# A change to a kernel

A Trainium2 kernel in raw Bass. Each change is traced through the code before it is run; then its result is given, and at the end why.

## The inputs

From the reference program:

~~~python
kernel_name = 'mk_prb_d2_jaxref_r8_0c3c84'
~~~

The reference program's inputs, by name, type and shape:

~~~text
L0_attn_x: float32 [8, 512, 128]
L0_attn_Q: float32 [64, 128, 16]
L0_attn_K: float32 [64, 128, 16]
L0_attn_V: float32 [64, 128, 16]
L0_attn_W: float32 [128, 64, 16]
L0_ffn_router_weight: float32 [32, 128]
L0_ffn_e_score_bias: float32 [32]
L0_ffn_gate_up_proj: float32 [32, 128, 128]
L0_ffn_down_proj: float32 [32, 128, 64]
L0_ffn_shared_gate_w: float32 [128, 128]
L0_ffn_shared_up_w: float32 [128, 128]
L0_ffn_shared_down_w: float32 [128, 128]
L1_attn_norm_w: float32 [128]
L1_attn_Wq: float32 [128, 128]
L1_attn_Wk: float32 [128, 64]
L1_attn_Wv: float32 [128, 64]
L1_attn_Wo: float32 [128, 128]
L1_attn_gate: float32 []
L1_attn_log_temperature: float32 []
L1_ffn_qweights: int32 [6, 128, 128]
L1_ffn_scales: float32 [6, 128, 8]
L1_ffn_biases: float32 [6, 128]
L1_ffn_lora_a: float32 [6, 32, 128]
L1_ffn_lora_b: float32 [6, 128, 32]
L1_ffn_ln_gamma: float32 [3, 128]
L1_ffn_ln_beta: float32 [3, 128]
~~~

## The kernel

This version passes the check below. Parts that the changes do not touch are left out, as marked.

~~~python
from contextlib import ExitStack
import concourse.bass as bass
from concourse import mybir
F32 = mybir.dt.float32
F32R = mybir.dt.float32r
BF16 = mybir.dt.bfloat16
I32 = mybir.dt.int32
U32 = mybir.dt.uint32
ACT = mybir.ActivationFunctionType
ALU = mybir.AluOpType
AX = mybir.AxisListType.X
P = 128
B, T, D = 8, 512, 128
# ... lines 14 to 16 left out
E, I, TOPK = 32, 64, 6
# ... lines 18 to 32 left out
G = 4
# ... lines 34 to 41 left out
TURNS = 5
VHALVES = H0 * DQ // 512
FILLS = TILES * VHALVES
RROWS = 3
# ... lines 46 to 62 left out
def build(nc, a, out_dram):
    with ExitStack() as ctx:
# ... lines 65 to 68 left out
        x_all = sb("x_all", [P, B, TILES, D])
# ... lines 70 to 122 left out
        rrow = sb("rrow", [P, RROWS, T])
# ... lines 124 to 140 left out
        acc_cols = rrow[:, 2, :]
        spread = crow[:, 0, :].rearrange("p (t d) -> p t d", d=D)
# ... lines 143 to 162 left out
        flat_rrow = rrow[:, :, :].rearrange("p n t -> p (n t)")
# ... lines 164 to 176 left out
        kn1 = [rows(room[g][:, 6 * T:7 * T]) for g in range(G)]
        y1t = [room[g][:, 7 * T:8 * T] for g in range(G)]
        QK = (H1 + KV1) * HD1
        sq1 = [rows(room[g][:, 6 * T:6 * T + TILES * QK]) for g in range(G)]
        psum = ctx.enter_context(nc.psum_tensor("psum", [P, 8, 512], F32))
        bank = [psum[:, i, :] for i in range(8)]
        TURN_BANK0 = [7, 2, 3, 5, 4]
        TURN_BANK0_FIRST = [6, 2, 3, 5, 4]
        def turn_bank(n, s):
            return bank[(TURN_BANK0 if n % PAIRS else TURN_BANK0_FIRST)[s]]
        def turn_bank1(k, s):
            if k == 2 * B - 1:
# ... lines 189 to 196 stand in the diff
        WEIGHTS_BANK = bank[6]
        UNIT_BANKS = [bank[0:2], bank[2:4]]
        def qk_banks(n):
            if n < ROUNDS0 and n % PAIRS < 3:
                return [(bank[4], bank[5]), (bank[6], bank[5]), (bank[7], bank[6])][n % PAIRS]
            if n >= ROUNDS0 and (n - ROUNDS0) % G == 1:
                return bank[4], bank[5]
            return bank[6], bank[7]
        VALUE_BANKS = [6, 4, 5]
        VALUE_BANK_FIRST = [2, 3, 4, 5, 4, 7, 4, 7]
        def value_bank(b, f):
            return bank[VALUE_BANKS[f % 3]] if b else bank[VALUE_BANK_FIRST[f]]
# ... lines 209 to 218 left out
        def copied1(n):
            return ROUNDS0 + n - n // G
# ... lines 221 to 276 left out
        pt1_ready = [sem(f"pt1_ready{s}") for s in range(TURNS)]
        spread_ready = sem("spread_ready")
        sums_turned = sem("sums_turned")
        rrow_ready = sem("rrow_ready")
# ... lines 281 to 284 left out
        y_divided = sem("y_divided")
# ... lines 286 to 291 left out
        y_ready = sem("y_ready")
# ... lines 293 to 303 left out
        acc_turned = sem("acc_turned")
        acc_done = sem("acc_done")
        x1_ready = sem("x1_ready")
        rows_done = sem("rows_done")
        rows_ready = sem("rows_ready")
        x1_var_ready = sem("x1_var_ready")
# ... lines 310 to 345 left out
        GROUPS = B // G
# ... lines 347 to 376 left out
        def _(sp):
            def load_x(b):
                sp.dma_start(x_all[:, b, :, :], x_v[b, :, :, :]).then_inc(x_loaded[b], 16)
            wqkv_v = a["wqkv"].rearrange("p (a b n) -> p a b n", a=3, n=P)
            half = TILES // 2
            sp.dma_start(x_all[:, 0, 0:half, :], x_v[0, :, 0:half, :]).then_inc(x_half_loaded, 16)
            sp.dma_start(x_all[:, 0, half:TILES, :], x_v[0, :, half:TILES, :]).then_inc(x_loaded[0], 16)
# ... lines 384 to 407 left out
            def spread_sums0(b, p):
                n = b * PAIRS + p
                if n >= RROWS:
                    sp.wait_ge(y_divided, n - RROWS + 1)
                for h in range(2):
                    sp.dma_start(rrow[h * DQ:(h + 1) * DQ, n % RROWS, :], sums[b, p, h, :].partition_broadcast(DQ)).then_inc(rrow0_loaded[n % RROWS], 16)
            for b in range(B):
# ... lines 415 to 428 left out
                if b == B - 2:
                    sp.wait_ge(hm_ready, (B - 1) * (UNITS - 1))
                    sp.wait_ge(y_divided, (B - 1) * PAIRS)
# ... lines 432 to 434 left out
            for b in range(B - 1):
                sp.wait_ge(rows_ready, b + 1)
                sp.dma_start(out_v[b, :, :, :], x_all[:, b, :, :]).then_inc(stored, 16)
            for half in range(2):
                t = slice(*LAST_TILES[half])
                sp.wait_ge(rows_ready, B + half)
                sp.dma_start(out_v[B - 1, :, t, :], x_all[:, B - 1, t, :]).then_inc(stored, 16)
            sp.wait_ge(stored, 16 * (B + 1))
        @block.gpsimd
        def _(pool):
# ... lines 445 to 469 left out
            def spread_sums1(n):
                pool.wait_ge(rinv_ready, ROUNDS0 + 2 * n + 2)
                if n:
                    pool.wait_ge(sums_turned, n)
                heads = rinv1[:, :].rearrange("p (h t) -> p t h", h=H1)
                pool.tensor_copy(spread[:, :, :].rearrange("p t (h m) -> p t h m", h=H1),
                                 heads.unsqueeze(3).to_broadcast([P, TILES, H1, HD1])).then_inc(spread_ready, 1)
            def divide_pair(b, p):
                n = b * PAIRS + p
                pool.wait_ge(rrow0_loaded[n % RROWS], 32 * (n // RROWS + 1))
                pool.wait_ge(y_ready, n + 1)
                pool.tensor_tensor(yt[:, p, :], yt[:, p, :], rrow[:, n % RROWS, :], ALU.mult).then_inc(y_divided, 1)
# ... lines 482 to 499 left out
            def split_w_out0():
                pool.wait_ge(w_out0_hi_ready, 1)
                setup.step(pool.tensor_scalar(w_out0[:, :, :], w_out0[:, :, :], OUT0, None, ALU.mult))
# ... lines 503 to 522 left out
            def second_layer_weights():
# ... lines 524 to 526 left out
                setup.step(pool.tensor_scalar(wf, wf, 1.0 / 7.5, -1.0, ALU.mult, ALU.add))
                pool.wait_ge(v_done, B * FILLS)
                pool.tensor_tensor(lin, wf, qs, ALU.mult).then_inc(wf_ready, 1)
            def inv_sqrt1(b):
                s = slice(b * TILES, (b + 1) * TILES)
                pool.wait_ge(x1_var_ready, b + 1)
                setup.step(pool.tensor_tensor(rstd[:, s], var[:, s], mhalf[:, s], ALU.pow))
                pool.tensor_tensor(nmr[:, s], nmean[:, s], rstd[:, s], ALU.mult)
                setup.step(pool.tensor_tensor(rsmall[:, 1, s], rstd[:, s], rstd[:, s], ALU.mult))
                setup.step(pool.tensor_tensor(rsmall[:, 1, s], rsmall[:, 1, s], mv[:, s, 1], ALU.mult))
                setup.step(pool.tensor_scalar(rsmall[:, 1, s], rsmall[:, 1, s], EPS_RMS, None, ALU.add))
                pool.tensor_tensor(rsmall[:, 0, s], rsmall[:, 1, s], mhalf[:, s], ALU.pow).then_inc(x1_rstd_ready, 1)
# ... lines 539 to 551 left out
            for b in range(B):
# ... lines 553 to 557 left out
                if 0 < b < B - 1:
                    inv_sqrt1(b - 1)
# ... lines 560 to 563 left out
            for q in range(GROUPS):
                n0 = q * G
                def inv_sqrt(k, g):
# ... lines 567 to 569 left out
                    pool.tensor_tensor(nmr[:, s], nmean[:, s], rstd[:, s], ALU.mult).then_inc(nmr_ready, 1)
                def add_rows1(g):
                    pool.wait_ge(tr1_done[g], q + 1)
                    pool.tensor_tensor(xn1[g], xn1[g], x_all[:, n0 + g, :, :], ALU.add).then_inc(xr_ready[g], 1)
# ... lines 574 to 577 left out
                def norm_qk(g):
                    pool.wait_ge(rn1_ready, 2 * (n0 + g) + 2)
                    rn = rn1[:, g, :].rearrange("p (t h) -> p t h", t=TILES)
                    setup.step(pool.tensor_tensor(rn[:, :, 0:H1], rn[:, :, 0:H1], temp1[:, 1:2].unsqueeze(1).to_broadcast([P, TILES, H1]), ALU.mult))
                    qv = qkv1[g][:, :, 0:H1 * HD1].rearrange("p t (h d) -> p t h d", d=HD1)
                    kv = qkv1[g][:, :, H1 * HD1:QK].rearrange("p t (h d) -> p t h d", d=HD1)
                    pool.tensor_tensor(qv, qv, rn[:, :, 0:H1].unsqueeze(3).to_broadcast([P, TILES, H1, HD1]), ALU.mult)
                    kn_v = kn1[g].rearrange("p t (h r d) -> p t h r d", r=H1 // KV1, d=HD1)
                    for r in range(H1 // KV1):
                        last = pool.tensor_tensor(kn_v[:, :, :, r, :], kv,
                                                  rn[:, :, H1:H1 + KV1].unsqueeze(3).to_broadcast([P, TILES, KV1, HD1]), ALU.mult)
                    last.then_inc(qkn_ready, 1)
                def norm_rows1(g):
                    s = slice((n0 + G + g) * TILES, (n0 + G + g + 1) * TILES)
                    x = xn1[g]
                    pool.wait_ge(rows_ready, n0 + g + 1)
                    pool.wait_ge(x1_rstd_ready, n0 + G + g + 1)
                    setup.step(pool.tensor_tensor(x, x_all[:, n0 + G + g, :, :], mv[:, s, 0].unsqueeze(2).to_broadcast([P, TILES, D]), ALU.subtract))
                    pool.tensor_tensor(x, x, rstd[:, s].unsqueeze(2).to_broadcast([P, TILES, D]), ALU.mult).then_inc(row1_ready[g], 1)
# ... lines 597 to 617 left out
                norm_qk(0)
                inv_sqrt(1, 2)
                inv_sqrt(1, 3)
                inv_norms(1, 0)
                add_rows1(3)
                inv_sqrt(2, 0)
                inv_sqrt(2, 1)
                inv_sqrt(2, 2)
                inv_sqrt(2, 3)
                inv_norms(1, 1)
                norm_qk(1)
                for g in range(2, G):
# ... lines 630 to 643 stand in the diff
        def _(act):
            def load_table(func):
                act.activation(table_out[:, :], mhalf[:, 0:1], func)
            act.wait_ge(pool_setup, 1)
            load_table(ACT.Exp)
            def high_wqkv(i):
                ab, pairs = WQKV_PIECES[i]
                act.wait_ge(wqkv_loaded[i], 16)
                act.activation(wqkv_hi[:, ab, pairs, :], wqkv_raw[:, ab, pairs, :], ACT.Copy).then_inc(wqkv_hi_ready, 1)
            high_wqkv(0)
            for half in range(2):
                c = slice(half * T // 2, (half + 1) * T // 2)
                act.wait_ge(tr_done, half + 1)
                act.activation(xt_hi[:, 0, c], bank[4 + half][:, 0:T // 2], ACT.Copy).then_inc(xt_hi_ready, 1)
            act.wait_ge(router_loaded, 16)
            act.activation(rw_hi, rw_raw, ACT.Copy).then_inc(rw_hi_ready, 1)
            high_wqkv(1)
            high_wqkv(2)
            def split_gu(k):
                u = GU_PIECES[k]
                act.wait_ge(gu_loaded, 16)
                act.activation(gu_hi[:, u, :], gu_raw[:, u, :], ACT.Copy).then_inc(gu_hi_ready, 1)
            def second_layer_weights():
                act.wait_ge(w_loaded, W_LOADS)
                act.activation(wqkv1[:, :], wqkv1[:, :], ACT.Copy, scale=norm_w[:, 0:1])
                act.activation(wo1[:, :], wo1[:, :], ACT.Copy, scale=gate1[:, 0:1]).then_inc(act_setup, 1)
# ... lines 670 to 672 left out
            def copy_xt(b):
                act.wait_ge(tr_done, b + 2)
                act.activation(xt_hi[:, b % 2, :], bank[4], ACT.Copy).then_inc(xt_hi_ready, 1)
# ... lines 676 to 691 left out
            def take_values(b, fills):
                for f in fills:
                    t, half = f // VHALVES, f % VHALVES
                    act.wait_ge(v_done, b * FILLS + f + 1)
                    act.activation(v_all[:, t, half * 512:(half + 1) * 512], value_bank(b, f), ACT.Copy).then_inc(v_taken, 1)
            def round_q(n, scale):
                act.wait_ge(qk_done, n * 2 + 1)
                act.activation(qk_hi[:, n % 2, 0, :], qk_banks(n)[0], ACT.Copy, scale=scale).then_inc(qk_hi_ready, 1)
            def round_k(n):
                act.wait_ge(qk_done, n * 2 + 2)
                act.activation(qk_hi[:, n % 2, 1, :], qk_banks(n)[1], ACT.Copy).then_inc(qk_hi_ready, 1)
            def take_tile1(rnd):
                act.wait_ge(turned, turn_count(rnd, 4))
                act.activation(pt[:, :, 0:2, 1, :], turn_bank(rnd, 4).rearrange("p (h j q) -> p h j q", h=2, q=P), ACT.Copy).then_inc(pt4_ready, 1)
# ... lines 706 to 710 left out
                    act.wait_ge(rinv_ready, ROUNDS0 + k - 1)
                for t in CHUNKS[c]:
                    w, o, s = P * (t + 1), SCORE_COL[t], slice(h * TILES + t, h * TILES + t + 1)
                    last = act.activation(probs[:, h * HALF + PROB[t]:h * HALF + PROB[t] + w], bank[score_bank1(k, c) + h][:, o:o + w],
                                          ACT.Exp, bias=mneg[:, s], accum_out=rsum[:, k % 2, s])
                last.then_inc(exp1_done[c][h], 1)
            def take_tile1_1(k):
                act.wait_ge(turned1[4], k + 1)
                act.activation(turned_rows1(k)[:, :, 0:2, 1, :], turn_bank1(k, 4).rearrange("p (h j q) -> p h j q", h=2, q=P), ACT.Copy).then_inc(pt1_ready[4], 1)
            def take_turned1(k, s):
                act.wait_ge(turned1[s], k + 1)
                act.activation(turned_rows1(k)[:, s % 2, :, 3 - s // 2, :], turn_bank1(k, s).rearrange("p (j q) -> p j q", q=P), ACT.Copy).then_inc(pt1_ready[s], 1)
# ... lines 723 to 729 stand in the diff
            def copy_y(n):
                act.wait_ge(y_done, n + 1)
                act.activation(yt[:, n % PAIRS, :], bank[6], ACT.Copy).then_inc(y_ready, 1)
            def high_rows(b, p):
                act.wait_ge(y_divided, b * PAIRS + p + 1)
                act.activation(yt_hi[p], yt[:, p, :], ACT.Copy).then_inc(yt_hi_ready, 1)
            def high_part(n, u):
                if u:
                    act.wait_ge(hm_ready, n // UNITS * (UNITS - 1) + u)
                else:
                    act.wait_ge(su_done, n + 1)
                if u >= 3:
                    act.wait_ge(down_done, n - 2)
                act.activation(hm_hi[u % 3], sg[u % 3], ACT.Copy).then_inc(hi_ready, 1)
            def copy_acc(b):
                act.wait_ge(acc_done, b + 1)
                act.activation(acc_cols, ACC, ACT.Copy).then_inc(acc_copied, 1)
# ... lines 747 to 751 left out
            def copy_combt(b):
                act.wait_ge(combt_done, b + 1)
                act.activation(combt, WEIGHTS_BANK[:, 0:P], ACT.Copy).then_inc(combt_ready, 1)
            def first_layer(b):
# ... lines 756 to 763 left out
                for p in range(PAIRS):
# ... lines 765 to 772 left out
                    elif b:
# ... lines 774 to 785 left out
                    if b == 0 and p >= PAIRS - len(DOWN_PIECES):
                        u = DOWN_PIECES[p - PAIRS + len(DOWN_PIECES)]
                        act.wait_ge(w_loaded, W_LOADS)
                        act.activation(down_hi[:, u, :], down_raw[:, u, :], ACT.Copy).then_inc(down_hi_ready, 1)
                    if b == 0 and p < len(GU_PIECES):
                        split_gu(p)
                    if b == 0 and p == len(GU_PIECES):
                        act.wait_ge(w_loaded, W_LOADS)
                        act.activation(w_out0_hi[:, :, :], w_out0[:, :, :], ACT.Copy, scale=OUT0).then_inc(w_out0_hi_ready, 1)
# ... lines 795 to 820 left out
            def take_ht(q, g, first=0):
                act.wait_ge(tr1_done[g], q + 1)
                act.activation(ht[g], bank[first + g], ACT.Copy).then_inc(ht_ready[g], 1)
            def norm_rows1(n0, g):
                act.wait_ge(x1_rstd_ready, n0 + g + 1)
                for t in range(TILES):
                    k = (n0 + g) * TILES + t
                    last = act.activation(xn1[g][:, t, :], x_all[:, n0 + g, t, :], ACT.Identity, scale=rstd[:, k:k + 1], bias=nmr[:, k:k + 1])
# ... lines 829 to 841 left out
            for q in range(GROUPS):
                n0 = q * G
                def take_qkv1(g):
# ... lines 845 to 847 left out
                    for t in range(TILES):
                        k = (n0 + g) * TILES + t
                        last = act.activation(qkv1[g][:, t, :], o[:, t * QKV1:(t + 1) * QKV1], ACT.Copy, scale=rsmall[:, 0, k:k + 1])
# ... lines 851 to 902 left out
                def copy_y1(g):
                    act.wait_ge(y_done, ROUNDS0 + n0 + g + 1)
                    act.activation(y1t[g], bank[6], ACT.Copy).then_inc(y_ready, 1)
                exps1(2 * n0, 0, 0)
                exps1(2 * n0, 0, 1)
                round_q(ROUNDS0 + n0 + 1, 1.0)
                round_k(ROUNDS0 + n0 + 1)
                exps1(2 * n0, 1, 1)
                exps1(2 * n0, 1, 0)
                for g in range(G):
                    ka = 2 * (n0 + g)
# ... lines 914 to 921 stand in the diff
                        exps1(ka, 1, 1)
                        exps1(ka, 1, 0)
                        exps1(ka, 2, 0)
                        exps1(ka, 2, 1)
                    exps1(kb, 0, 1)
                    exps1(kb, 0, 0)
                    if g == 0:
                        take_turned1(ka, 1)
                        take_turned1(ka, 2)
                        exps1(ka, 2, 0)
# ... lines 932 to 944 stand in the diff
                        exps1(kb + 1, 0, 0)
                        exps1(kb + 1, 0, 1)
                    if g + 2 < G:
                        round_q(ROUNDS0 + n0 + g + 2, 1.0)
                if q + 1 < GROUPS:
                    load_table(ACT.Gelu)
                    take_ht(q + 1, 0)
                take_tile1_1(2 * (n0 + G) - 1)
                if q + 1 == GROUPS:
                    first, second = (slice(lo * P, hi * P) for lo, hi in LAST_TILES)
                    act.wait_ge(y_done, ROUNDS0 + B)
                    act.activation(y1t[G - 1][:, first], LAST_Y_BANKS[0][:, first], ACT.Copy).then_inc(y_ready, 1)
                    act.wait_ge(sums_turned, B)
                    act.wait_ge(y_divided, ROUNDS0 + B - 1)
                    act.activation(rrow[:, 0, second], LAST_SUMS_BANKS[1][:, second], ACT.Copy).then_inc(rrow_ready, 1)
                    break
                take_sums1(n0 + G - 1)
                if q + 1 < GROUPS:
                    take_ht(q + 1, 1)
        @block.vector
        def _(dve):
            chain = Chain(dve, dve_chain, 0)
            def stats0(b):
                dve.wait_ge(x_loaded[b], 16)
                for t in range(TILES):
                    last = dve.bn_stats(stats[:, b * TILES + t, :], x_all[:, b, t, :])
# ... lines 971 to 977 left out
            def norm_tile(b, t, dst):
                return dve.tensor_scalar(dst[:, t, :], x_all[:, b, t, :], mv_b[:, b, t, 0:1], rstd_b[:, b, t:t + 1], ALU.subtract, ALU.mult)
# ... lines 980 to 1010 left out
            def route_probabilities(b):
# ... lines 1012 to 1016 left out
                chain.step(dve.tensor_tensor(rl[:, :, :], rexp[:, :, :], over_experts(ri), ALU.mult))
# ... lines 1018 to 1028 left out
            def route_weights(b):
# ... lines 1030 to 1032 left out
                chain.step(dve.tensor_tensor(comb[:, :, :], comb[:, :, :], rl[:, :, :], ALU.mult))
                chain.step(dve.tensor_reduce(sm, comb[:, :, :], AX, ALU.add))
                chain.step(dve.tensor_scalar(sm, sm, NORM_MIN, None, ALU.max))
            def route_divide():
                chain.step(dve.reciprocal(ri, sm))
                dve.tensor_tensor(comb_et, comb[:, :, :], over_experts(ri), ALU.mult).then_inc(comb_ready, 1)
            def route(b, p):
                if p == 1:
                    route_probabilities(b)
                if p == 2:
                    route_top()
                if p == 3:
                    route_mark()
                if p == 4:
                    route_weights(b)
                if p == 5:
                    route_divide()
                if p == 6 and b < B - 1:
# ... lines 1051 to 1058 stand in the diff
                                         ALU.mult, ALU.subtract).then_inc(qk_lo_ready, 1)
            def rest_k(n):
                dve.wait_ge(qk_hi_ready, n * 2 + 2)
                dve.tensor_tensor(qk_lo[:, n % 2, 1, :], qk_banks(n)[1], qk_hi[:, n % 2, 1, :].bitcast(F32), ALU.subtract).then_inc(qk_lo_ready, 1)
            def take_turned(rnd, steps):
                for s in steps:
                    dve.wait_ge(turned, turn_count(rnd, s))
                    dve.tensor_copy(pt[:, s % 2, :, 3 - s // 2, :], turn_bank(rnd, s).rearrange("p (j q) -> p j q", q=P)).then_inc(pt_ready, 1)
            mneg_h = mneg[:, :].rearrange("p (h t) -> p h t", h=2)
            def row_maxima(rnd, c):
                dve.wait_ge(scored, max_count(rnd, c))
                for t in CHUNKS[c]:
# ... lines 1071 to 1077 left out
            def take_turned1(k, steps):
                for s in steps:
                    dve.wait_ge(turned1[s], k + 1)
                    dve.tensor_copy(turned_rows1(k)[:, s % 2, :, 3 - s // 2, :], turn_bank1(k, s).rearrange("p (j q) -> p j q", q=P)).then_inc(pt1_ready[s], 1)
# ... lines 1082 to 1094 left out
            def first_variances(half):
                s = slice(half * TILES // 2, (half + 1) * TILES // 2)
                dve.wait_ge(x_loaded[0] if half else x_half_loaded, 16)
                for t in range(TILES)[s]:
                    last = dve.bn_stats(stats[:, t, :], x_all[:, 0, t, :])
# ... lines 1100 to 1127 left out
            def gate(n, u):
                dve.wait_ge(silu_done, n + 1)
                dve.tensor_tensor(sg[u % 3], sg[u % 3], UNIT_BANKS[u % 2][1], ALU.mult).then_inc(su_done, 1)
# ... lines 1131 to 1133 left out
            def hidden(b, u):
# ... lines 1135 to 1137 left out
                dve.tensor_tensor(sg[u % 3], sg[u % 3], crow[:, m % CROWS, :], ALU.mult).then_inc(hm_ready, 1)
            def add_rows(b):
                dve.wait_ge(acc_turned, b + 1)
                x = x_all[:, b, :, :].rearrange("p t d -> p (t d)")
                dve.tensor_tensor(x, x, rows_bank(b), ALU.add).then_inc(x1_ready, 1)
# ... lines 1143 to 1148 left out
            def first_layer(b):
# ... lines 1150 to 1159 left out
                        row_maxima(n + 1, 0)
                    route(b, p)
                    take_turned(n, range(3))
                    invert_sums(n)
                    if p < PAIRS - 2:
                        rest_q(n + 2, SCALE0)
                        rest_k(n + 2)
                    if p < PAIRS - 1:
                        take_turned(n, [3])
                    if p == PAIRS - 2 and b:
                        add_rows(b - 1)
                n = b * PAIRS + PAIRS - 1
# ... lines 1172 to 1178 stand in the diff
                        rest_q((b + 1) * PAIRS, SCALE0)
                        rest_k((b + 1) * PAIRS)
                    if u:
                        hidden(b, u)
                    if u and u - 1 not in POOL_LO:
                        low_part(b * UNITS + u - 1, u - 1)
                    if b < B - 1:
                        if u == NORM_AFTER:
                            norm_rows(b + 1, xn)
                    if b < B - 1:
                        if u == ROWS_AFTER:
                            split_xt(b + 1)
                        if u == LOGITS_AFTER:
                            take_logits(b + 1)
                    elif u == LORA_AFTER:
                        add_lora()
                low_part(b * UNITS + UNITS - 1, UNITS - 1)
            def add_row_stats(b, src):
                for t in range(TILES):
                    last = dve.bn_stats(stats[:, b * TILES + t, :], src[:, t, :])
                chain.step(last)
            def row_stats(b, src, out_sem):
                add_row_stats(b, src)
                sum_row_stats(b, out_sem)
            def sum_row_stats(b, out_sem):
                s = slice(b * TILES, (b + 1) * TILES)
                for t in range(TILES):
                    last = dve.bn_aggr(mv[:, b * TILES + t, :], stats[:, b * TILES + t, :])
                chain.step(last)
                dve.tensor_scalar(nmean[:, s], mv[:, s, 0], -1.0, None, ALU.mult)
                dve.tensor_scalar(var[:, s], mv[:, s, 1], EPS, None, ALU.add).then_inc(out_sem, 1)
            def norm_rows1(n0, g):
                dve.wait_ge(x1_rstd_ready, n0 + g + 1)
                for t in range(TILES):
                    k = (n0 + g) * TILES + t
                    last = dve.tensor_scalar(xn1[g][:, t, :], x_all[:, n0 + g, t, :], mv[:, k, 0:1], rstd[:, k:k + 1], ALU.subtract, ALU.mult)
# ... lines 1215 to 1217 left out
            def stats1(q, k, g):
                dve.wait_ge(lin_done, (q * BLOCKS + k) * G + g + 1)
                row_stats(q * G + g, rows(bank[g]), var1_ready)
# ... lines 1221 to 1223 left out
            for q in range(GROUPS):
                n0 = q * G
                def square_qk(g):
                    dve.wait_ge(qkv1_ready, n0 + g + 1)
                    chain.step(dve.tensor_tensor(sq1[g], qkv1[g][:, :, 0:QK], qkv1[g][:, :, 0:QK], ALU.mult))
# ... lines 1229 to 1264 left out
                add_hidden(1, 2)
                rest_k(ROUNDS0 + n0)
                add_hidden(1, 3)
                stats1(q, 2, 2)
                stats1(q, 2, 3)
                row_maxima1(2 * n0, 0)
                take_ffn(0)
                square_qk(3)
                take_ffn(1)
                sum_squares(3)
                take_ffn(2)
                row_maxima1(2 * n0, 1)
# ... lines 1277 to 1282 stand in the diff
                                      ALU.add).then_inc(rows_ready, 1)
                for g in range(G):
# ... lines 1285 to 1292 stand in the diff
                    if g:
                        row_maxima1(ka, 2)
# ... lines 1295 to 1304 stand in the diff
                    if g == 0:
                        for h in range(2):
                            dve.wait_ge(exp1_done[2][h], ka + 1)
# ... lines 1308 to 1314 stand in the diff
                        take_turned1(kb, [3])
                        add_attention(g - 1)
# ... lines 1317 to 1331 stand in the diff
                    y = y1t[G - 1]
                    dve.wait_ge(sums_turned, B)
# ... lines 1334 to 1340 stand in the diff
                        dve.tensor_tensor(x[:, c], LAST_ROWS_BANKS[half][:, c], past[:, c], ALU.add).then_inc(rows_ready, 1)
                    break
# ... lines 1343 to 1349 stand in the diff
                add_attention(G - 1)
                if q + 1 < GROUPS:
                    dve.wait_ge(rows_ready, n0 + G)
                    norm_rows1(n0 + G, G - 1)
                    stats1(q + 1, 0, 2)
        @block.tensor
        def _(pe):
            mm = nc.tensor.matmul
            K = dict(skip_group_check=True)
            def transpose_rows(dst, src):
                for t in range(TILES):
                    last = nc.tensor.transpose(dst[:, t * P:(t + 1) * P], src[:, t, :], ident[:, :])
                return last
# ... lines 1363 to 1367 left out
            def add_lora():
                pe.wait_ge(lora_loaded, 16 * len(lora_loads))
                pe.wait_ge(rinv0_copied, B)
                pe.wait_ge(y_ready, ROUNDS0)
# ... lines 1372 to 1381 left out
            def project_values(b, fills):
                for f in fills:
# ... lines 1384 to 1391 left out
                    elif f >= 3:
                        pe.wait_ge(v_taken, b * FILLS + f - 2)
                    elif f:
# ... lines 1395 to 1442 left out
            def turn1(k, s):
                blocks(turn_bank1(k, s), s).then_inc(turned1[s], 1)
            def turn_blocks(rnd, s):
                blocks(turn_bank(rnd, s), s).then_inc(turned, 1)
            def blocks(dst, s):
                part = [(s % 2, 3, j) for j in range(4)] if s < 2 else [(s % 2, 2, j) for j in range(3)] + [(s % 2, 0, 0)]
                if s == 4:
                    part = [(h, 1, j) for h in range(2) for j in range(2)]
                for i, (h, t, j) in enumerate(part):
                    v = h * HALF + PROB[t] + j * P
                    last = nc.tensor.transpose(dst[:, i * P:(i + 1) * P], probs[:, v:v + P], ident[:, :])
# ... lines 1454 to 1460 stand in the diff
                nc.tensor.transpose(SUMS[0:PAIRS * 2 * TILES, 0:P], rinv0[:, :], ident[:, :]).then_inc(rinv0_turned, 1)
            def weigh_values(Y, heads, m):
                for k in range(TILES):
                    first = max(k, 1)
                    for i, (rows_t, v) in enumerate(heads):
                        c = i * m
                        last = mm(Y[c:c + m, first * P:T], v(k), rows_t[:, k, first:TILES, :].rearrange("p t q -> p (t q)"),
                                  start=(k == 0), stop=(k == TILES - 1), tile_position=(0, c), **K)
                for i, (rows_t, v) in enumerate(heads):
                    c = i * m
                    last = mm(Y[c:c + m, 0:P], v(0), rows_t[:, 3, 2, :], start=False, stop=True, tile_position=(0, c), **K)
# ... lines 1472 to 1500 left out
            def project_last_out(i):
                pe.wait_ge(w_out0_whole, 1)
                pe.wait_ge(y_divided, (B - 1) * PAIRS + 2 * i + 2)
# ... lines 1504 to 1568 left out
            def slot(n):
# ... lines 1570 to 1578 left out
                elif b:
                    project_out(b - 1, 2)
                    project_out(b - 1, 3).then_inc(acc_done, 1)
                if p == PAIRS - 1:
                    if b:
                        pe.wait_ge(x1_ready, b)
# ... lines 1585 to 1588 left out
                if p < PAIRS - 2:
                    if p:
                        pe.wait_ge(y_ready, n)
# ... lines 1592 to 1596 left out
                else:
                    pe.wait_ge(y_ready, n)
# ... lines 1599 to 1620 left out
            def units(b):
# ... lines 1622 to 1630 left out
                pe.wait_ge(y_ready, n)
                weigh_pair(n)
                turn_sums0(b)
                for u in range(2, UNITS):
                    project_unit(b, u)
                    if b < B - 1:
# ... lines 1637 to 1640 left out
                        if u == QK_AFTER:
                            pe.wait_ge(y_ready, n + 1)
# ... lines 1643 to 1646 left out
                    elif u == LORA_AFTER:
                        add_lora()
                    elif u in TURN1_AFTER:
# ... lines 1650 to 1705 left out
            for q in range(GROUPS):
# ... lines 1707 to 1712 left out
                def weigh_batch(g):
                    v1 = (H1 + KV1) * HD1
                    for s in range(TURNS):
                        pe.wait_ge(pt1_ready[s], 2 * (n0 + g) + 2)
# ... lines 1717 to 1727 left out
                def project_qkv(g):
# ... lines 1729 to 1731 left out
                    elif q == 0:
                        pe.wait_ge(acc_copied, B)
                    else:
                        pe.wait_ge(y_divided, ROUNDS0 + n0)
                        pe.wait_ge(rows_ready, n0 - 1)
                    o = psum[:, 6:8, :].rearrange("p b n -> p (b n)")
                    for t in range(TILES):
                        last = mm(o[:, t * QKV1:(t + 1) * QKV1], ht[g][:, t * P:(t + 1) * P], wqkv1[:, :], start=True, stop=True)
                    last.then_inc(qkv1_done, 1)
                def turn_norm(k, g):
                    if g > 1:
                        pe.wait_ge(gt_ready, (q * BLOCKS + k) * G + g - 1)
# ... lines 1744 to 1750 stand in the diff
                    last.then_inc(znt_done, 1)
                def lin_out(k, g):
                    pe.wait_ge(gt_ready, (q * BLOCKS + k) * G + g + 1)
                    mm(bank[g], lin[:, 2 * k + 1, :], gt[g], start=True, stop=True).then_inc(f_done, 1)
                def last_out(g, half):
                    pe.wait_ge(gt_ready, (q * BLOCKS + BLOCKS - 1) * G + g + 1)
                    if half == 0:
                        mm(ffn_bank(g), bias_on[0:96, :], bias_bf[0:96, NLIN - 1, :].unsqueeze(1).to_broadcast([96, TILES, D]), start=True, stop=False, **K)
                    for t in range(half * TILES // 2, (half + 1) * TILES // 2):
                        c = slice(t * P, (t + 1) * P)
                        mm(ffn_bank(g)[:, c], ht[g][:, c], ident[:, :], is_transpose=True, start=False, stop=False, **K)
                        last = mm(ffn_bank(g)[:, c], gt[g][:, c], lin[:, NLIN - 1, :], start=False, stop=True, **K)
# ... lines 1763 to 1795 left out
                pe.wait_ge(qkv1_ready, n0 + G)
                turn_q(0)
                if q == 0:
                    turn_acc(B - 1)
                lin_in(q, 2, 0)
                lin_out(1, 1)
                turn_norm(1, 2)
                if q == 0:
                    pe.wait_ge(x1_ready, B)
                turn_k(0)
                lin_in(q, 2, 1)
                turn_norm(1, 3)
# ... lines 1808 to 1814 stand in the diff
                        last = mm(rows1_bank(g)[:, c], y1t[g][:, c], wo1[:, :], start=True, stop=True)
                    last.then_inc(rows_done, 1)
                def last_rows(half):
                    pe.wait_ge(y_divided, ROUNDS0 + B + half)
                    lo, hi = LAST_TILES[half]
                    for t in range(lo, hi):
                        c = slice(t * P, (t + 1) * P)
                        last = mm(LAST_ROWS_BANKS[half][:, c], y1t[G - 1][:, c], wo1[:, :], start=True, stop=True)
# ... lines 1823 to 1829 stand in the diff
                    pe.wait_ge(pt1_ready[0], k + 1)
                    pe.wait_ge(pt1_ready[1], k + 1)
                    weigh_tile(0, 3, range(0, 2))
                    pe.wait_ge(exp1_done[1][1], k + 1)
                    turn1(k, 3)
                    for h in range(2):
                        pe.wait_ge(exp1_done[2][h], k + 1)
                    turn1(k, 4)
                    weigh_tile(0, 3, range(2, 4))
                    pe.wait_ge(pt1_ready[2], k + 1)
                    pe.wait_ge(pt1_ready[3], k + 1)
# ... lines 1841 to 1843 left out
                    for half, (lo, hi) in enumerate(LAST_TILES):
                        for t in range(lo, hi):
                            last = nc.tensor.transpose(LAST_SUMS_BANKS[half][:, t * P:(t + 1) * P], spread[:, t, :], ident[:, :])
                    last.then_inc(sums_turned, 1)
                    pe.wait_ge(pt1_ready[4], k + 1)
# ... lines 1849 to 1874 left out
                def first_pair(k):
# ... lines 1876 to 1889 left out
                    pe.wait_ge(pt1_ready[0], k + 1)
                    pe.wait_ge(pt1_ready[1], k + 1)
                    tile_products1(k, 2, 1)
                    masks1(k, 2).then_inc(scored1[2], 1)
                def even_pair(k, g):
                    pe.wait_ge(pt1_ready[1], k)
                    pe.wait_ge(pt1_ready[3], k)
# ... lines 1897 to 1900 left out
                    pe.wait_ge(pt1_ready[2], k)
                    pe.wait_ge(pt1_ready[4], k)
# ... lines 1903 to 1906 left out
                        pe.wait_ge(qk_lo_ready, (ROUNDS0 + n0 + g + 1) * 2 + 1)
                    weigh_batch(g - 1)
                    pe.wait_ge(exp1_done[1][1], k + 1)
                    turn1(k, 1)
                    if g + 1 < G:
                        pe.wait_ge(qk_lo_ready, (ROUNDS0 + n0 + g + 1) * 2 + 2)
                    else:
                        pe.wait_ge(rows_ready, n0 + g - 1)
                    turn1(k, 3)
                    pe.wait_ge(exp1_done[1][0], k + 1)
                    turn1(k, 0)
# ... lines 1918 to 1924 stand in the diff
                        pe.wait_ge(pt1_ready[1], k)
                    else:
                        for h in range(2):
                            pe.wait_ge(exp1_done[0][h], k + 1)
                    masks1(k, 1, True)
                    if g + 1 < G:
                        pe.wait_ge(qk_lo_ready, (ROUNDS0 + n0 + g + 1) * 2 + 2)
                        if g:
                            for h in range(2):
                                pe.wait_ge(exp1_done[0][h], k + 1)
                        else:
                            pe.wait_ge(pt1_ready[2], k)
                            pe.wait_ge(pt1_ready[3], k)
                        products_beside(k).then_inc(scored1[1], 1)
                    else:
# ... lines 1940 to 1949 stand in the diff
                    tile_products1(k, 2, 1)
                    masks1(k, 2).then_inc(scored1[2], 1)
# ... lines 1952 to 1958 stand in the diff
                        turn1(k - 1, 4)
                    for h in range(2):
                        pe.wait_ge(exp1_done[0][h], k + 1)
                    turn1(k, 0)
# ... lines 1963 to 1978 stand in the diff
                        else:
                            pe.wait_ge(pt1_ready[4], k)
                        turn_k(g + 2)
                    for h in range(2):
                        pe.wait_ge(exp1_done[2][h], k + 1)
                    turn1(k, 4)
                    turn1(k, 2)
                for g in range(G):
                    k = 2 * (n0 + g)
                    if g:
                        even_pair(k, g)
                    else:
                        first_pair(k)
                    odd_pair(k + 1, g)
                if q + 1 < GROUPS:
# ... lines 1994 to 2000 stand in the diff
                weigh_batch(G - 1)
                turn_rows(q + 1, 2)
                lin_in(q + 1, 0, 1)
                output_rows(G - 1)
                lin_in(q + 1, 0, 2)
def kernel(**inputs):
    import numpy as _np
    import concourse.bacc as _bacc
    from concourse import mybir as _mybir
    from concourse.bass_utils import run_bass_kernel_spmd as _run
    g = {k: _np.asarray(v) for k, v in inputs.items()}
# ... lines 2012 to 2050 left out
~~~

## The check

Each version is built for the chip and then run in the instruction-level simulator with its race detector on. The run must end, and the outputs must be finite and agree with the reference within bounds. A version can fail by a data race, a semaphore race, a deadlock, NaN or inf, wrong values, a read of memory that it has not written, or a refusal by the build. The simulator fills memory that was never written with NaN and refuses most reads of bytes that still belong to an earlier tile. The race detector takes semaphore waits and drains, with what follows from them, as order. Queue order serves between TensorE's matmuls and transposes, except in the row-tile case below; on another engine it does not order a compute instruction's write after an earlier compute instruction's read, whatever the distance. It also counts as data races, when nothing orders them, two engines on one PSUM bank and 32-partition quadrant, reads included; two matmuls from different row tiles of one tiling mode into one bank and quadrant; and two Pool instructions in which different Q7 cores both read or both write the same 16 partitions, the cores being counted from each operand's start partition. A wait on an engine's compute instruction covers its earlier compute instructions. Most reads of SBUF or PSUM bytes last written under another tensor's name are refused, padding included.

## Change 1, to the kernel above

~~~diff
--- before.py
+++ after.py
@@ -189,8 +189,9 @@
                 return bank[[6, 0, 1, 2, 3][s]]
             if k % 2:
                 return bank[[6, 2, 4, 3, 5][s]]
-            return bank[([2, 3, 4, 7, 7] if k % (2 * G) else [6, 7, 0, 1, 7])[s]]
+            return bank[([2, 3, 4, 7, 6] if k % (2 * G) else [6, 7, 0, 1, 7])[s]]
         SUMS = bank[5]
+        SUMS1 = bank[7]
         ACC = bank[7]
         def rows_bank(b):
             return bank[7]
@@ -630,14 +631,11 @@
                     inv_norms(g, 0)
                     inv_norms(g, 1)
                     norm_qk(g)
+                if q + 1 < GROUPS:
+                    inv_sqrt1(B - 2)
+                    inv_sqrt1(B - 1)
                 for g in range(G):
                     spread_sums1(n0 + g)
-                    if q == 0 and 0 < g < G - 1:
-                        inv_sqrt1(B - 3 + g)
-                    if g < G - 1:
-                        pool.wait_ge(rrow_ready, n0 + g + 1)
-                        pool.wait_ge(y_ready, copied1(n0 + g + 1))
-                        pool.tensor_tensor(y1t[g], y1t[g], rrow[:, 0, :], ALU.mult).then_inc(y_divided, 1)
                     if q + 1 < GROUPS and g:
                         norm_rows1(g - 1)
         @block.scalar
@@ -723,7 +721,7 @@
             def take_sums1(n):
                 act.wait_ge(sums_turned, n + 1)
                 act.wait_ge(y_divided, ROUNDS0 + n)
-                act.activation(rrow[:, 0, :], SUMS, ACT.Copy).then_inc(rrow_ready, 1)
+                act.activation(rrow[:, 0, :], SUMS1, ACT.Copy).then_inc(rrow_ready, 1)
             def take_sums0(b):
                 act.wait_ge(rinv0_turned, b + 1)
                 act.activation(rinv0_rows, SUMS[0:PAIRS * 2 * TILES, 0:P], ACT.Copy).then_inc(rinv0_copied, 1)
@@ -914,8 +912,6 @@
                     kb = ka + 1
                     if g:
                         take_tile1_1(ka - 1)
-                        if q == 0 and g > 1:
-                            take_turned1(ka - 1, 2)
                         if g + 1 < G:
                             round_k(ROUNDS0 + n0 + g + 1)
                     if g:
@@ -932,13 +928,16 @@
                         exps1(ka, 2, 1)
                     if g:
                         copy_y1(g - 1)
-                        take_sums1(n0 + g - 1)
-                    if g:
+                        take_turned1(ka, 2)
                         take_tile1_1(ka)
                     exps1(kb, 1, 0)
+                    if kb == 2 * B - 1:
+                        take_turned1(kb, 0)
                     exps1(kb, 1, 1)
                     if g == 0:
                         take_tile1_1(ka)
+                    elif kb < 2 * B - 1:
+                        take_turned1(kb, 0)
                     exps1(kb, 2, 0)
                     exps1(kb, 2, 1)
                     if g + 1 < G:
@@ -1051,8 +1050,8 @@
                     stats0(b + 1)
                 if p == 7 and b < B - 1:
                     variances0(b + 1)
-                    if b:
-                        add_row_stats(b - 1, x_all[:, b - 1, :, :])
+                if p == 7 and b:
+                    add_row_stats(b - 1, x_all[:, b - 1, :, :])
             def rest_q(n, scale):
                 dve.wait_ge(qk_hi_ready, n * 2 + 1)
                 dve.scalar_tensor_tensor(qk_lo[:, n % 2, 0, :], qk_banks(n)[0], scale, qk_hi[:, n % 2, 0, :].bitcast(F32),
@@ -1172,7 +1171,7 @@
                 for u in range(UNITS):
                     if u == 0:
                         take_turned(n, [3])
-                        if 0 < b < B - 1:
+                        if b:
                             sum_row_stats(b - 1, x1_var_ready)
                     gate(b * UNITS + u, u)
                     if b < B - 1 and u == QK_AFTER + 1:
@@ -1277,6 +1276,10 @@
                 rest_q(ROUNDS0 + n0 + 1, 1.0)
                 row_maxima1(2 * n0 + 1, 0)
                 rest_k(ROUNDS0 + n0 + 1)
+                def divide(g, n0=n0):
+                    dve.wait_ge(sums_turned, n0 + g + 1)
+                    dve.wait_ge(y_ready, copied1(n0 + g + 1))
+                    dve.tensor_tensor(y1t[g], y1t[g], SUMS1, ALU.mult).then_inc(y_divided, 1)
                 def add_attention(g, n0=n0):
                     dve.wait_ge(rows_done, n0 + g + 1)
                     dve.tensor_tensor(x_all[:, n0 + g, :, :].rearrange("p t d -> p (t d)"), rows1_bank(g), xn1[g].rearrange("p t d -> p (t d)"),
@@ -1285,8 +1288,7 @@
                     ka = 2 * (n0 + g)
                     kb = ka + 1
                     if g:
-                        if q or g == 1:
-                            take_turned1(ka - 1, [2])
+                        take_turned1(ka - 1, [2])
                         if g + 1 < G:
                             rest_q(ROUNDS0 + n0 + g + 1, 1.0)
                         row_maxima1(ka, 1)
@@ -1295,10 +1297,13 @@
                         if g + 1 < G:
                             rest_k(ROUNDS0 + n0 + g + 1)
                         row_maxima1(kb, 0)
-                        take_turned1(ka, [1, 0, 2, 3])
+                        take_turned1(ka, [1, 0, 3])
                         invert_sums1(ka)
                     else:
                         take_turned1(ka, [0, 3])
+                        if q == 0:
+                            dve.wait_ge(x1_ready, B)
+                            add_row_stats(B - 1, x_all[:, B - 1, :, :])
                         take_ffn(G - 1)
                         row_maxima1(ka, 2)
                     row_maxima1(kb, 1)
@@ -1308,7 +1313,9 @@
                     row_maxima1(kb, 2)
                     if g == 0:
                         invert_sums1(ka)
-                    take_turned1(kb, [0])
+                        take_turned1(kb, [0])
+                    else:
+                        divide(g - 1)
                     if kb == 2 * B - 1:
                         take_turned1(kb, [1, 2])
                         invert_sums1(kb)
@@ -1317,15 +1324,15 @@
                         break
                     if g + 1 < G:
                         row_maxima1(kb + 1, 0)
-                    if g:
+                    if g == 1:
                         add_attention(g - 1)
                     take_turned1(kb, [1])
+                    if q == 0 and g == 0:
+                        sum_row_stats(B - 1, x1_var_ready)
                     invert_sums1(kb)
                     take_turned1(kb, [3])
-                    if q == 0 and 0 < g < G - 1:
-                        b = B - 3 + g
-                        dve.wait_ge(x1_ready, b + 1)
-                        row_stats(b, x_all[:, b, :, :], x1_var_ready)
+                    if g > 1:
+                        add_attention(g - 1)
                 if q + 1 == GROUPS:
                     x, past = (v.rearrange("p t d -> p (t d)") for v in (x_all[:, B - 1, :, :], xn1[G - 1]))
                     cols = [slice(lo * P, hi * P) for lo, hi in LAST_TILES]
@@ -1334,7 +1341,7 @@
                     dve.wait_ge(y_ready, copied1(B) + 1)
                     dve.tensor_tensor(y[:, cols[0]], y[:, cols[0]], LAST_SUMS_BANKS[0][:, cols[0]], ALU.mult).then_inc(y_divided, 1)
                     dve.wait_ge(y_done, ROUNDS0 + B + 1)
-                    dve.wait_ge(rrow_ready, B)
+                    dve.wait_ge(rrow_ready, GROUPS)
                     dve.tensor_tensor(y[:, cols[1]], LAST_Y_BANKS[1][:, cols[1]], rrow[:, 0, cols[1]], ALU.mult).then_inc(y_divided, 1)
                     for half, c in enumerate(cols):
                         dve.wait_ge(rows_done, n0 + G + half)
@@ -1343,7 +1350,7 @@
                 take_turned1(2 * (n0 + G) - 1, [2])
                 stats1(q + 1, 0, 0)
                 dve.wait_ge(y_done, ROUNDS0 + n0 + G)
-                dve.wait_ge(rrow_ready, n0 + G)
+                dve.wait_ge(rrow_ready, q + 1)
                 dve.tensor_tensor(y1t[G - 1], bank[6], rrow[:, 0, :], ALU.mult).then_inc(y_divided, 1)
                 if q + 1 < GROUPS:
                     stats1(q + 1, 0, 1)
@@ -1454,7 +1461,7 @@
                 return last
             def turn_sums1(n):
                 pe.wait_ge(spread_ready, n + 1)
-                transpose_rows(SUMS, spread).then_inc(sums_turned, 1)
+                transpose_rows(SUMS1, spread).then_inc(sums_turned, 1)
             def turn_sums0(b):
                 pe.wait_ge(rinv_ready, (b + 1) * PAIRS)
                 pe.wait_ge(pt_ready, (b + 1) * PAIRS * (TURNS - 1))
@@ -1744,7 +1751,7 @@
                     elif k:
                         pe.wait_ge(gt_ready, (q * BLOCKS + k - 1) * G + g + 3)
                     elif q and g:
-                        pe.wait_ge(rrow_ready, n0)
+                        pe.wait_ge(rrow_ready, q)
                     for t in range(TILES):
                         pe.wait_ge(zn_ready, ((q * BLOCKS + k) * G + g) * TILES + t + 1)
                         last = nc.tensor.transpose(bank[4 + g % 2][:, t * P:(t + 1) * P], zn[g][:, t, :], ident[:, :])
@@ -1808,7 +1815,6 @@
                 lin_out(1, 2)
                 lin_out(1, 3)
                 def output_rows(g, n0=n0):
-                    pe.wait_ge(rrow_ready, n0 + g + 1)
                     pe.wait_ge(y_divided, ROUNDS0 + n0 + g + 1)
                     for t in range(TILES):
                         c = slice(t * P, (t + 1) * P)
@@ -1823,7 +1829,6 @@
                     last.then_inc(rows_done, 1)
                 def finish(k):
                     turn1(k, 1)
-                    pe.wait_ge(pt1_ready[4], k)
                     output_rows(G - 2)
                     pe.wait_ge(exp1_done[1][0], k + 1)
                     turn1(k, 2)
@@ -1918,7 +1923,6 @@
                     for h in range(2):
                         pe.wait_ge(exp1_done[2][h], k + 1)
                     turn1(k, 2)
-                    turn_sums1(n0 + g - 1)
                 def odd_pair(k, g):
                     if g:
                         pe.wait_ge(pt1_ready[0], k)
@@ -1940,10 +1944,9 @@
                         tile_products1(k, 1, 2)
                         tile_products1(k, 1, 0).then_inc(scored1[1], 1)
                     if g:
-                        pe.wait_ge(pt1_ready[3], k)
+                        pe.wait_ge(y_ready, copied1(n0 + g))
                         turn1(k - 1, 4)
                         pe.wait_ge(pt1_ready[2], k)
-                        pe.wait_ge(rrow_ready, n0 + g)
                     else:
                         pe.wait_ge(qk_lo_ready, (ROUNDS0 + n0 + 1) * 2 + 2)
                         pe.wait_ge(ffn_ready, n0 + G)
@@ -1952,7 +1955,9 @@
                     if g + 1 < G:
                         masks1(k + 1, 0).then_inc(scored1[0], 1)
                     if g:
-                        pe.wait_ge(y_ready, copied1(n0 + g - 1))
+                        pe.wait_ge(pt1_ready[3], k)
+                        turn_sums1(n0 + g - 1)
+                        pe.wait_ge(pt1_ready[4], k)
                     else:
                         for h in range(2):
                             pe.wait_ge(exp1_done[2][h], k)
@@ -1963,16 +1968,17 @@
                     if k == 2 * B - 1:
                         finish(k)
                         return
-                    if g:
-                        pe.wait_ge(pt1_ready[4], k)
-                        output_rows(g - 1)
                     pe.wait_ge(exp1_done[1][0], k + 1)
                     turn1(k, 1)
+                    if g == 1:
+                        output_rows(g - 1)
                     if g + 2 < G:
                         pe.wait_ge(pt1_ready[0], k + 1)
                         turn_q(g + 2)
                     pe.wait_ge(exp1_done[1][1], k + 1)
                     turn1(k, 3)
+                    if g > 1:
+                        output_rows(g - 1)
                     if g + 2 < G:
                         if g:
                             pe.wait_ge(rows_ready, n0 + g)
@@ -1994,7 +2000,7 @@
                     turn_rows(q + 1, 0)
                 if q + 1 == GROUPS:
                     break
-                pe.wait_ge(pt1_ready[4], 2 * (n0 + G))
+                pe.wait_ge(rows_ready, n0 + G - 1)
                 turn_sums1(n0 + G - 1)
                 turn_rows(q + 1, 1)
                 lin_in(q + 1, 0, 0)
~~~

### Trace

1. Hunks, in order.
- `turn_bank1`: even k with k % 8 != 0 sends s = 4 to bank 6 instead of 7. `SUMS1 = bank[7]` is new.
- Pool: `inv_sqrt1(6)`, `inv_sqrt1(7)` move ahead of the spread loop. Pool no longer divides `y1t[g]`.
- ACT: `take_sums1` reads bank 7 and runs only for g = 3. ACT takes (ka, 2) and (kb, 0) for g > 0.
- DVE layer 0: stats and sums now also run in b = 7, for batch 6.
- DVE layer 1: new `divide`, new takes, stats of batch 7 in q = 0, g = 0.
- `rrow_ready` targets become GROUPS, q + 1 and q.
- PE: `turn_sums1` moves to `odd_pair`; waits and `output_rows` move.

2. Constants: G = 4, GROUPS = 2, PAIRS = 8, ROUNDS0 = 64 (consistent with the p == 7 tests and 8 batches), so `copied1(n)` = 64 + n - n//4.

3. Does even s = 4 in bank 6 overwrite Y? For g = 1, `weigh_batch(0)` writes bank 6 and `copy_y1(0)` raises `y_ready` to 65. PE now waits `y_ready, copied1(1)` = 65 before `turn1(2, 4)`. g = 3: target 67, raised by `copy_y1(2)`. q = 1, g = 1: copied1(5) = 68, the fourth copy. q = 1, g = 3: copied1(7) = 70, matching 67 + 3. ACT then reads bank 6 in `take_tile1_1(ka)`, and PE waits `pt1_ready[4], k` before `turn1(k, 0)` writes bank 6 again. Closed.

4. Bank 7 through g = 1: `turn1(2, 3)` writes it and DVE takes it. PE waits `pt1_ready[3], 3`, then `turn_sums1(0)` writes it. `divide(0)` reads it after `sums_turned` 1 and raises `y_divided` to 65. Next comes `output_rows(0)`, which waits 65. The definition of `rows1_bank` is left out. If it is bank 7, that wait covers the read of the sums. `turn_k(3)` (bank 7) waits `rows_ready` 1, which `add_attention(0)` gives after the divide on the same queue.
In g = 2, `output_rows(1)` comes after `turn1(5, 3)`. The next `turn1(6, 3)` waits `rows_ready, n0 + 2`. After g = 3 PE waits `rows_ready` 3 before `turn_sums1(3)`. Bank 7 holds.

5. The removed waits. `rrow_ready, n0 + g` kept bank 5 until ACT had read the sums; the sums no longer use bank 5. At the end of q = 0 the wait `pt1_ready[4], 8` goes, while `turn1(7, 4)` is in bank 5. The next printed writes are sums in bank 7, `turn_rows(1, 1)`, which `take_ht` reads at bank 1, and `lin_in(1, 0, 0)`, whose rows `stats1` reads at bank 0. `weigh_batch(3)` then waits all five `pt1_ready[s]` at 8. `turn_norm(0, 1)` into bank 5 is later. In `finish`, the removed `pt1_ready[4], k` has already been met in `odd_pair`. Closed.

6. `rrow_ready` counts: `take_sums1(3)` gives 1; the last-half copy gives 2. DVE waits q + 1 = 1, then GROUPS = 2; PE waits q = 1. `take_sums1(3)` waits `y_divided` 67, after three divides. DVE divides `y1t[3]` to 68, and q = 1 brings 69, 70, 71, and ACT waits 64 + 7 = 71. The last two reach 72 and 73, as `last_rows` expects. Each count is exact.

7. Can DVE's `y_divided` increment meet a wait meant for Pool's? `divide(0)` waits `y_ready` 65, which needs PE's second-layer Y. PE reached that only after `project_last_out` waited up to 64 from Pool. `rrow[:, 0]` reuse follows the same order. Not a semaphore race.

8. Split takes. s = 0: DVE takes ka, ACT takes kb for g > 0. PE waits `pt1_ready[0], k` before `turn1(k, 0)`, so the increments have an order. Before the next even turn, `weigh_batch` waits for the whole previous pair. s = 2: ACT takes ka, DVE takes kb at the next g; PE waits `pt1_ready[2], k` between them. For k = 15 ACT takes 0, DVE `[1, 2]`, and DVE no longer takes 0. No duplicate and no gap. For the `turned_rows1` buffers, each take waits on a transpose issued after `weigh_batch`; a wait on a TensorE instruction covers its earlier ones.

9. Cycles, at g = 1. ACT: exps of ka, exps(3, 0), `copy_y1(0)`, take (2, 2), take (2, 4). PE: the last wait before `turn1(2, 2)` is `exp1_done[2]` of ka; `turn1(2, 4)` needs `y_ready` 65, already issued; scores of chunk 2 need `pt1_ready[2]` 3, ahead of `take_tile1_1(2)` on ACT. `turn_sums1(0)` needs DVE's take of (2, 3), issued before `row_maxima1(3, 1)`. DVE's `divide(0)` follows `row_maxima1(3, 2)`, whose scores precede the sums on PE. `turn1(3, 0)` then feeds ACT, after both exps of chunk 1 for g = 1. At k = 15 ACT's take precedes exps(15, 1, 1), and of the exps of k = 15 `turn1(15, 0)` waits only for `exp1_done[0]`. No cycle.

10. Pool: `inv_sqrt1(7)` blocks `spread_sums1(0)` until `x1_var_ready` 8. First layer b = 1..7 gives 7, and `sum_row_stats(7)` gives 8 in DVE g = 0, before `invert_sums1(1)`. That DVE code depends on `turned1[1]` of k = 1, not on Pool's spread. Pool's `norm_rows1(0)` after `spread_sums1(1)` waits `rows_ready` 1, which `add_attention(0)` gives ahead of `invert_sums1(3)`. `norm_rows1(1)` before `spread_sums1(3)` waits 2, and that also comes from g = 2. Closed.

11. Batch 7 stats: DVE waits `x1_ready, B` before `bn_stats`. PE waited the same value before `turn_k(0)`, so `add_rows(7)` is already issued. `chain.step(last)` orders the stats before `bn_aggr`. `stats1` in q = 0 does not touch the rows of batch 7.

12. Batch 6 stats at b = 7, p = 7: `add_rows(6)` writes `x_all[:, 6]` at p = 6, then `bn_stats` reads it on DVE. The Trainium skill says a same-engine read after write needs a semaphore. For b < 7 `variances0` sits between; for b = 7 it does not. PE in `slot` at p = 7 waits `x1_ready, b`, and DVE's `row_maxima` in that round waits `scored`. Whether a score counted there comes after PE's wait lies in left-out lines of `first_layer` and `slot`. The printed lines show no race, but do not close this one entirely.

13. Legality: `divide` reads SBUF and one PSUM tensor on VectorE and writes SBUF; that is allowed, since only one input is PSUM. GpSimd has no PSUM operand. `SUMS1` is written in full (four 128-column transposes) before each read.

14. Weighing: the counts, bank 6 and bank 7 handovers and the queue orders all close on printed waits. The riskiest new access is DVE's read of `SUMS1` in bank 7 beside PE's turns and row outputs, closed by `pe.wait_ge(y_divided, ROUNDS0 + n0 + g + 1)`. The residual risk is step 12, a possible data race. The forecast is a pass.

Verdict before the run: it passes the check (chance of passing: 76 in 100).

### Result

The version failed with a data race.

~~~text
RaceCondition: Single-core race (core 0)
READ(x_all) without proper synchronization with prior op WRITE(x_all) which is DVE instruction #1342, but this READ is only synchronized with DVE instructions through #1341.
Prior Instruction I-7479 : DVE TensorTensor wait:S[acc_turned]>=7 out=[dt.float32@x_all_set+3072:[[4096, 128], [1, 512]]] in=[dt.float32@x_all_set+3072:[[4096, 128], [1, 512]], dt.float32@psum_set+3584:[[4096, 128], [1, 512]]] op=AluOpType.add  update:S[x1_ready]++1
Current Instruction I-7485 : DVE BNStats out=[dt.float32@stats_set+144:[[192, 128], [1, 6]]] in=[dt.float32@x_all_set+3072:[[4096, 128], [1, 128]]] 
~~~

## Trying a fix

Step 12 found this. The write is `add_rows(6)`, DVE instruction #1342, updating `x_all[:, 6]` (offset 3072); the read is `bn_stats` in b = 7, synchronized only through #1341. The repair waits for that add's own increment, `x1_ready` 7, before the stats.

~~~diff
--- before.py
+++ after.py
@@ -1052,4 +1052,5 @@
                     variances0(b + 1)
                 if p == 7 and b:
+                    dve.wait_ge(x1_ready, b)
                     add_row_stats(b - 1, x_all[:, b - 1, :, :])
             def rest_q(n, scale):
~~~

`add_rows(b - 1)` raises `x1_ready` to b, so at b = 7 the wait for 7 covers #1342. The increment is already issued ahead on the same queue, so no deadlock arises, and for b from 1 to 6 the wait is redundant. Batch 7 already has its own `x1_ready, B` wait. The remaining risk is a second fault later in layer 1, where the bank 6 and bank 7 handovers rest partly on left-out lines. Chance of passing: 80 in 100.

The patched version passed the check.

The run confirms that `dve.wait_ge(x1_ready, b)` closes the reported race and that no further fault hid behind it; the patched version was not run on a chip. The patch cures the fault: at b = 7 the add has to complete before the statistics start. It keeps the whole change. That the wait is "redundant" for b from 1 to 6 rests on left-out lines: the version before the change has the same reads of batches 0 to 5 without it and passes the check, but the wait that covers them is not printed.

## Why change 1 failed

The check decides this: queue order on DVE does not serve, while a wait does. Before the change, batch 6 took its statistics in layer 1 behind `dve.wait_ge(x1_ready, b + 1)`, a wait for 7, and the change deleted it. The reads of batches 0 to 5 stood there already and passed the check; what covers them is in left-out lines, likely waits inside `variances0`.

Chip harm is unclear. The Trainium skill's VectorE page says DRAIN does not make a same-engine read after write safe, but for a wide tile it measured a stale tail, which one intervening op removes. Here tile 0 is read first, and the tail of the add's output only by the fourth `bn_stats`.

The trace in hindsight. Step 12 reached the right pair, cited the right rule and noted that `variances0` is missing at b = 7. It then hoped that PE's wait for `x1_ready` fed some score DVE waited for, and said "The printed lines show no race". Step 14 ranked this as residual risk, named DVE's read of `SUMS1` as the riskiest new access, and forecast a pass. Its claim that the bank 7 handovers "all close on printed waits" says too much, since the definition of `rows1_bank` is left out, as step 4 notes.

What was not weighed is the contrast inside the diff. The deleted DVE block had its own wait on the writer, and the new batch 7 statistics have `dve.wait_ge(x1_ready, B)`. Only the batch 6 read lost its wait and gained none, while `add_rows(b - 1)` is issued one slot earlier on the same engine. PE's wait would help only if DVE then waited on PE work issued after it, or on an increment that follows from such work through another engine. The printed lines show a call of `row_maxima(n + 1, 0)` before `route(b, p)`, with its guard left out, and do not place its `scored` count after PE's wait; the failing run shows that nothing there covered the add.

Step 12 is right that `variances0` sits between for b < 7 and not at b = 7. What could give order there is a wait in its unprinted body, not its position.

To carry over. When a change moves a read on an engine other than TensorE to a new place or widens its guard, list the wait that the old place had on the writer. Then find a wait or a drain that covers the writer at the new place for every trip, the newly admitted last one above all. For a compute writer, a wait on a later compute instruction of its engine, or one that follows from it through another engine, also serves. If there is none, the read is a fault for this check, even behind a write on its own engine. Where left-out lines could hold the wait, the question stays open and should weigh heavily in the forecast.
